# A change to a kernel

A Trainium2 kernel in raw Bass. Each change is traced through the code before it is run; then its result is given, and at the end why.

## The inputs

The reference program's inputs, by name, type and shape:

~~~text
L0_attn_x: float32 [8, 512, 128]
L0_attn_W_qkv: float32 [3072, 128]
L0_attn_b_qkv: float32 [3072]
L0_attn_W_o: float32 [128, 1024]
L0_attn_b_o: float32 [128]
L0_ffn_gate_w: float32 [8, 128]
L0_ffn_w_up: float32 [8, 256, 128]
L0_ffn_w_down: float32 [8, 128, 256]
L0_ffn_expert_bias: float32 [8]
L1_attn_Wq: float32 [128, 128]
L1_attn_Wk: float32 [128, 128]
L1_attn_Wv: float32 [128, 128]
L1_ffn_w_gate: float32 [352, 128]
L1_ffn_w_up: float32 [352, 128]
L1_ffn_w_down: float32 [128, 352]
~~~

## The kernel

This version passes the check below. Parts that the changes do not touch are left out, as marked.

~~~python
from contextlib import ExitStack
import concourse.bass as bass
from concourse import mybir
ALU = mybir.AluOpType
ACT = mybir.ActivationFunctionType
AX = mybir.AxisListType.X
F32 = mybir.dt.float32
F32R = mybir.dt.float32r
BF16 = mybir.dt.bfloat16
I32 = mybir.dt.int32
P = 128
def macaron_kernel(nc, x_in, W_qkv, b_qkv, W_o, b_o, gate_w, w_up, w_down, expert_bias,
                   Wq, Wk, Wv, f_gate, f_up, f_down, out, stages=("moe0", "attn0", "moe1", "ffn0", "attn1", "ffn1")):
    NB, S, D = x_in.shape
# ... lines 15 to 19 left out
    NPR = b_qkv.shape[0] // 3 // P
    DH = P // 2
# ... lines 22 to 31 left out
    with ctx:
# ... lines 33 to 69 left out
        at = 0
# ... lines 71 to 77 left out
        at = 0
        v = [carve(TPB * HD).rearrange("p (t n) -> p t n", n=HD) for _ in range(2)]
        prob = [carve(2 * ROWS[TPB]).rearrange("p (h n) -> p h n", h=2) for _ in range(2)]
        at = 0
# ... lines 82 to 100 left out
        xmax = sb("xmax", [P, S // BLK])
        xscale = sb("xscale", [P, S // BLK])
        xnudged = sb("xnudged", [P, S // BLK])
        xinv = sb("xinv", [P, S // BLK])
        a_max = [sb(f"a_max{i}", [P, 2]) for i in range(2)]
        a_sum = [sb(f"a_sum{i}", [P, 1]) for i in range(2)]
        a_inv = [sb(f"a_inv{i}", [P, 1]) for i in range(4)]
        r_ln = sb("r_ln", [P, TPB])
        q_twice = [sb(f"q_twice{i}", [P, 2, S], F32R) for i in range(2)]
        k_parts = [sb(f"k_parts{i}", [P, 2, S], F32R) for i in range(2)]
        q_lo = [sb(f"q_lo{i}", [P, S], F32R) for i in range(2)]
        nmax = [sb(f"nmax{i}", [P, 2 * TPB]) for i in range(2)]
        sums = [sb(f"sums{i}", [P, 2 * TPB]) for i in range(2)]
        rinv = [sb(f"rinv{i}", [P, 2 * TPB]) for i in range(2)]
        vscaled = [sb(f"vscaled{i}", [P, 2 * TPB, DH]) for i in range(2)]
        zT = [sb(f"zT{i}", [P, S]) for i in range(2)]
        mv = sb("mv", [P, TPB, 2])
        st6 = sb("st6", [P, TPB, 6])
        rstd = sb("rstd", [P, TPB])
        shift = sb("shift", [P, TPB])
        rstd_pow = sb("rstd_pow", [P, TPB])
        yn = sb("yn", [P, TPB, D])
        yT_hi = [sb(f"yT_hi{i}", [P, S], F32R) for i in range(2)]
        yT_lo = [sb(f"yT_lo{i}", [P, S], F32R) for i in range(2)]
        exp_l = sb("exp_l", [P, TPB, NE])
        den = sb("den", [P, TPB, NE])
        score = sb("score", [P, TPB, NE])
        biased = sb("biased", [P, TPB, NE])
        beats = sb("beats", [P, TPB, NE, NE])
        ties = sb("ties", [P, TPB, NE, NE])
        rank = sb("rank", [P, TPB, NE])
        wsel = sb("wsel", [P, TPB, NE])
        wrest = sb("wrest", [P, TPB, NE])
        w3 = sb("w3", [P, TPB, 3, NE], BF16)
        w3T = [sb(f"w3T{i}", [3 * NE, S], BF16) for i in range(2)]
        wb = [sb(f"wb{i}", [P, S]) for i in range(2)]
        tbuf = [sb(f"tbuf{i}", [P, S]) for i in range(3)]
        hbuf = [sb(f"hbuf{i}", [P, S]) for i in range(3)]
        oT = sb("oT", [P, S])
        load = sems("load", "x0 x up down gate bias qkv wo f w1")
        setup = sems("setup", "id_zero id consts tri pick mask tr hi lo pad fq bv bvc")
        done = sems("done", " ".join(stages))
        stored = sem("stored")
# ... lines 144 to 150 stand in the diff
        M = {}
        own = {}
        for name in stages:
            kind = name if name in kinds else name[:-1]
            if kind not in own:
                own[kind] = [sems(kind, kinds[kind]), 0]
            M[name] = own[kind][0] if name in kinds else tuple(own[kind])
            own[kind][1] += NPAIR
        def after(name):
            return done[stages[stages.index(name) - 1]]
        def alone(eng):
            eng.sem_inc(passed, 1)
        def weight_groups():
            flat_hi, flat_lo = (w[:, :, :].rearrange("p c n -> p (c n)") for w in (qkvT_hi, qkvT_lo))
            router = [([stage[0:NE, 2 * CH, :]], gateT_hi[:, :], gateT_lo[:, :], load["gate"], 16)]
            up = [([stage[:, 4 * g + k, :] for k in range(4)], upT_hi[:, 4 * g:4 * g + 4, :], upT_lo[:, 4 * g:4 * g + 4, :],
                   load["up"], 16) for g in range(CH // 4)]
            down = [([stage[:, CH + 4 * g + k, :] for k in range(4)], downT[:, 4 * g:4 * g + 4, :], None, load["down"], 16)
                    for g in range(CH // 4)]
            qkv = [([stage[:, Q0 + 4 * g + k, :] for k in range(4)], flat_hi[:, g * S:(g + 1) * S], flat_lo[:, g * S:(g + 1) * S],
                    load["qkv"], 48) for g in range(3 * NPR // 4)]
            wo = [([stage[:, O0 + 4 * g + k, :] for k in range(4)], woT[:, 4 * g:4 * g + 4, :], None, load["wo"], 16)
                  for g in range(NPR // 4)]
            fp4 = [([fstage[0:min(P, F - t * P), (w * FT + t) * P:(w * FT + t + 1) * P] for t in range(FT)], dst, None,
                    setup["fq"], QSTEPS) for w, dst in enumerate((fgT[:, :], fuT[:, :]))]
            fp4 += [([fstage[:, (2 * FT + t) * P:(2 * FT + t + 1) * P] for t in range(FT)], fdT[:, :, :], None,
                     setup["fq"], QSTEPS)]
            return router + up, down, qkv + wo, fp4
        QSTEPS = 10
        ACT_STEP = 6
        PARTS = [1 + CH // 4, CH // 4, 3 * NPR // 4 + NPR // 4, 3]
        def numbered(part):
            n0 = sum(PARTS[:part])
            return [(n0 + i, bank[7] if part == 3 else bank[(n0 + i) % 4], group)
                    for i, group in enumerate(weight_groups()[part])]
        Q0 = 2 * CH + 1
        O0 = Q0 + 3 * NPR
        MAGIC = 1.5 * 2.0 ** 22
        def quant_steps(vec, pool, y, val, exp, q, mx, sc, nud, inv):
            blocks = y.shape[1] // BLK
            yb, vb, eb, qb = (t.rearrange("p (b k) -> p b k", k=BLK) for t in (y, val, exp, q))
            wide = [P, blocks, BLK]
            over = lambda t: t[:, 0:blocks].rearrange("p (b a) -> p b a", a=1).broadcast_to(wide)
            return [
# ... lines 195 to 197 left out
                lambda: vec.reciprocal(inv[:, 0:blocks], nud[:, 0:blocks]),
                lambda: pool.tensor_tensor(vb, yb, over(inv), ALU.mult),
                lambda: vec.tensor_scalar(exp.bitcast(I32), val.bitcast(I32), 0x40800000, None, ALU.bitwise_and),
                lambda: nc.scalar.activation(exp, exp, ACT.Identity, scale=MAGIC / 2, bias=magic[:, :]),
                lambda: vec.tensor_tensor(val, val, exp, ALU.add),
                lambda: vec.tensor_tensor(val, val, exp, ALU.subtract),
# ... lines 204 to 253 left out
        def weights_tensor(pe, part):
            for n, b, (tiles, hi, lo, ready, count) in numbered(part):
                pe.wait_ge(ready, count)
                back = 1 if part == 3 else 4
                if n >= back:
                    pe.wait_ge(setup["hi"], n - back + 1)
                    if part < 3:
                        pe.wait_ge(setup["lo"], n - back + 1)
# ... lines 262 to 265 left out
        def weights_scalar(act, part):
            for n, b, (tiles, hi, lo, ready, count) in numbered(part):
                act.wait_ge(setup["tr"], n + 1)
                width = sum(t.shape[0] for t in tiles)
                nc.scalar.activation(hi, b[:, 0:width], ACT.Copy).then_inc(setup["hi"], 1)
        def weights_vector(dve, part):
            for n, b, (tiles, hi, lo, ready, count) in numbered(part):
                dve.wait_ge(setup["hi"], n + 1)
                width = sum(t.shape[0] for t in tiles)
                if lo is not None:
                    ins = nc.vector.tensor_tensor(lo, b[:, 0:width], hi.bitcast(F32), ALU.subtract)
                else:
                    ins = nc.vector.engine_nop()
                ins.then_inc(setup["lo"], 1)
# ... lines 280 to 294 left out
        def ln_stats(dve, s, T, n, links):
            for t in range(TPB):
                nc.vector.bn_stats(st6[:, t, :], x[:, T.tile(n, t), :]).then_inc(s["dch"], 1)
            for t in range(TPB):
                dve.wait_ge(s["dch"], T.of(links, n, t + 1))
                if t == 0:
                    dve.wait_ge(s["rstd"], T.of(1, n))
                    dve.wait_ge(s["yn"], T.of(TPB, n))
                alone(dve)
                nc.vector.bn_aggr(mv[:, t, :], st6[:, t, :]).then_inc(s["stat"], 1)
        def ln_norm(dve, s, T, n):
            dve.wait_ge(s["rstd"], T.of(1, n + 1))
            dve.wait_ge(s["yT"], T.of(1, n))
            for t in range(TPB):
                nc.vector.tensor_scalar(yn[:, t, :], x[:, T.tile(n, t), :], mv[:, t, 0:1], rstd[:, t:t + 1],
                                        ALU.subtract, ALU.mult).then_inc(s["yn"], 1)
        def ln_norm_scalar(act, s, T, n):
            act.wait_ge(s["rstd"], T.of(1, n + 1))
            act.wait_ge(s["yT"], T.of(1, n))
            for t in range(TPB):
                nc.scalar.activation(yn[:, t, :], x[:, T.tile(n, t), :], ACT.Identity, scale=rstd[:, t:t + 1],
                                     bias=shift[:, t:t + 1]).then_inc(s["yn"], 1)
        def ln_rstd(pool, s, T, n, rms=False, shifted=False):
            links = 6 if rms else 3 if shifted else 1
            k = 0
            def link(ins):
                nonlocal k
                k += 1
                ins.then_inc(s["pch"], 1)
                pool.wait_ge(s["pch"], T.of(links, n, k))
                alone(pool)
            pool.wait_ge(s["stat"], T.of(TPB, n + 1))
            pool.wait_ge(s["yn"], T.of(TPB, n))
            alone(pool)
            link(nc.gpsimd.tensor_scalar(rstd_pow[:, :], mv[:, :, 1], LN_EPS, None, ALU.add))
            if shifted:
                link(nc.gpsimd.tensor_tensor(rstd[:, :], rstd_pow[:, :], minus_half[:, :], ALU.pow))
                link(nc.gpsimd.tensor_tensor(shift[:, :], mv[:, :, 0], rstd[:, :], ALU.mult))
                nc.gpsimd.tensor_tensor(shift[:, :], shift[:, :], minus_one[:, :], ALU.mult).then_inc(s["rstd"], 1)
                return
            if not rms:
                nc.gpsimd.tensor_tensor(rstd[:, :], rstd_pow[:, :], minus_half[:, :], ALU.pow).then_inc(s["rstd"], 1)
# ... lines 337 to 342 left out
            nc.gpsimd.tensor_tensor(rstd[:, :], rstd_pow[:, :], r_ln[:, :], ALU.mult).then_inc(s["rstd"], 1)
        def following(name):
            i = stages.index(name) + 1
            if i == len(stages):
                return None
            s, base = M[stages[i]] if isinstance(M[stages[i]], tuple) else (M[stages[i]], 0)
            return s, Turn(0, 2, base), stages[i] if stages[i] in kinds else stages[i][:-1]
        def next_stats(dve, name, s, T, updated, count):
            dve.wait_ge(updated, count)
            dve.wait_ge(s["rstd"], T.of(1, 2))
            dve.wait_ge(s["yn"], T.of(TPB, 2))
            if following(name):
                s2, T2, kind = following(name)
                ln_stats(dve, s2, T2, 0, 8 if kind == "moe" else TPB)
        def next_rstd(pool, name, s, T):
            pool.wait_ge(s["yn"], T.of(TPB, 2))
            if following(name):
                s2, T2, kind = following(name)
                ln_rstd(pool, s2, T2, 0, rms=kind == "attn0", shifted=kind == "ffn")
        def next_norm_vector(dve, name, s, T):
            if following(name) and following(name)[2] != "ffn":
                dve.wait_ge(s["yT"], T.of(1, 2))
                ln_norm(dve, *following(name)[0:2], 0)
        def next_norm_scalar(act, name, s, T):
            if following(name) and following(name)[2] == "ffn":
                act.wait_ge(s["yT"], T.of(1, 2))
                ln_norm_scalar(act, *following(name)[0:2], 0)
        def next_quantise(eng, name, ks):
            if following(name) and following(name)[2] == "ffn":
                s2, T2, _ = following(name)
                for k in ks:
                    if k:
                        eng.wait_ge(s2["xq"], T2.of(QSTEPS, 0, k))
                    else:
                        eng.wait_ge(s2["yn"], T2.of(TPB, 1))
                    x_steps()[k]().then_inc(s2["xq"], 1)
        G = 2 * CH
        class Turn:
            def __init__(self, i, batches=2, base=0):
                self.i, self.batches, self.base = i, batches, base
            def at(self, per, k):
                return self.i * per + (self.base * per + k)
            def of(self, per, n, k=0):
                return self.at(per * self.batches, per * n + k)
            def tile(self, n, t=0):
                return self.i * (self.batches * TPB) + (n * TPB + t)
# ... lines 389 to 401 left out
        def moe_vector(dve, name):
            s, base = M[name]
            LINKS = 8
            def prep_lo(T, n):
                dve.wait_ge(s["hi"], T.at(2, n + 1))
                nc.vector.tensor_tensor(yT_lo[n % 2][:, :], bank[7][:, :], yT_hi[n % 2][:, :].bitcast(F32),
                                        ALU.subtract).then_inc(s["lo"], 1)
# ... lines 409 to 412 left out
            def prep_rank(T, n):
# ... lines 414 to 418 left out
                nc.vector.tensor_tensor(ties[:, :, :, :], bi, bj, ALU.is_equal).then_inc(s["dch"], 1)
                nc.vector.tensor_tensor(beats[:, :, :, :], bi, bj, ALU.is_gt).then_inc(s["dch"], 1)
                dve.wait_ge(s["dch"], T.at(2 * LINKS, base + 1))
                nc.vector.tensor_tensor(ties[:, :, :, :], ties[:, :, :, :], tr, ALU.mult).then_inc(s["dch"], 1)
                dve.wait_ge(s["dch"], T.at(2 * LINKS, base + 3))
                nc.vector.tensor_tensor(beats[:, :, :, :], beats[:, :, :, :], ties[:, :, :, :], ALU.add).then_inc(s["dch"], 1)
                dve.wait_ge(s["dch"], T.at(2 * LINKS, base + 4))
# ... lines 426 to 433 left out
            def add_out(T, n):
                dve.wait_ge(s["outT"], T.at(2, n + 1))
# ... lines 436 to 489 left out
        def moe_gpsimd(pool, name):
            s, base = M[name]
            STEPS = 6
            def prep(T, n):
# ... lines 494 to 503 left out
                alone(pool)
# ... lines 505 to 510 left out
                alone(pool)
# ... lines 512 to 514 left out
                alone(pool)
                link(nc.gpsimd.tensor_copy(w3[:, :, 0, :], wsel[:, :, :]))
                link(nc.gpsimd.tensor_tensor(wrest[:, :, :], wsel[:, :, :], w3[:, :, 0, :], ALU.subtract))
                alone(pool)
                link(nc.gpsimd.tensor_copy(w3[:, :, 1, :], wrest[:, :, :]))
                link(nc.gpsimd.tensor_tensor(wsel[:, :, :], wrest[:, :, :], w3[:, :, 1, :], ALU.subtract))
                alone(pool)
# ... lines 522 to 537 left out
        def moe_scalar(act, name):
            s, base = M[name]
            def prep_hi(T, n):
                act.wait_ge(s["yT"], T.at(2, n + 1))
                act.wait_ge(s["u"], T.at(G, max(0, (n - 1) * CH)))
                nc.scalar.activation(yT_hi[n % 2][:, :], bank[7][:, :], ACT.Copy).then_inc(s["hi"], 1)
# ... lines 544 to 547 left out
            def prep_w3T(T, n):
                act.wait_ge(s["w3Tp"], T.at(2, n + 1))
                act.wait_ge(s["bc"], T.at(2 * NE, max(0, (n - 1) * NE)))
                nc.scalar.activation(w3T[n % 2][:, :], bank[7][0:3 * NE, 0:S // 2].bitcast(BF16), ACT.Copy).then_inc(s["w3T"], 1)
            def bcast(T, e):
                act.wait_ge(s["bc"], T.at(2 * NE, e + 1))
                act.wait_ge(s["t"], T.at(G, max(0, CPE * (e - 1))))
                nc.scalar.activation(wb[e % 2][:, :], bank[5][:, :], ACT.Copy).then_inc(s["wb"], 1)
# ... lines 556 to 559 left out
            def evac(T, n):
                act.wait_ge(s["d"], T.at(G, (n + 1) * CH))
                act.wait_ge(s["outT"], T.at(2, n))
                nc.scalar.activation(oT[:, :], bank[3 + n % 2][:, :], ACT.Copy, scale=0.5).then_inc(s["oT"], 1)
# ... lines 564 to 600 left out
        def moe_tensor(pe, name):
            s, base = M[name]
            def prep_transpose(T, n):
                pe.wait_ge(s["yn"], T.at(2 * TPB, (n + 1) * TPB))
                pe.wait_ge(s["w3T"], T.at(2, n))
                for t in range(TPB):
                    last = nc.tensor.transpose(bank[7][:, t * P:(t + 1) * P], yn[:, t, :], ident[:, :])
                last.then_inc(s["yT"], 1)
            def prep_logits(T, n):
                pe.wait_ge(s["lo"], T.at(2, n + 1))
# ... lines 611 to 631 left out
            def up(T, g, first):
                n, c = g // CH, g % CH
                if c == 0:
                    pe.wait_ge(s["lo"], T.at(2, n + 1))
# ... lines 636 to 640 left out
            def down(T, g, first):
                n, c = g // CH, g % CH
                pe.wait_ge(s["h"], T.at(G, g + 1))
                if c == 0:
                    pe.wait_ge(s["oT"], T.at(2, before(n - 1, first)))
                nc.tensor.matmul(bank[3 + n % 2][:, :], downT[:, c, :], hbuf[g % G % 3][:, :], start=c == 0, stop=c == CH - 1)\
                    .then_inc(s["d"], 1)
            def out_transpose(T, n):
                pe.wait_ge(s["oT"], T.at(2, n + 1))
                pe.wait_ge(s["acc"], T.at(2, n))
                for t in range(TPB):
                    last = nc.tensor.transpose(bank[6][:, t * P:(t + 1) * P], oT[:, t * P:(t + 1) * P], ident[:, :])
                last.then_inc(s["outT"], 1)
            def body(T, first, last):
                for g in range(G):
                    for n, o in ((1, 0), (2, CH)):
                        if n == 2 and last:
                            continue
                        if g == o + 4:
                            prep_transpose(T, n)
                        if g == o + 7:
                            prep_logits(T, n)
                        if g == o + 13:
                            prep_w3(T, n)
                    up(T, g, first)
                    if g % CPE == CPE - 1 and (g + 1 < G or not last):
                        bcast(T, (g + 1) // CPE)
                    if g >= 2 or not first:
                        down(T, g - 2, first)
                    if g == 3 and not first:
                        out_transpose(T, -1)
                    if g == CH + 3:
                        out_transpose(T, 0)
                    if name == stages[0] and last and g == G - 4:
                        weights_tensor(pe, 3)
                if last:
                    down(T, G - 2, first)
                    down(T, G - 1, first)
                    out_transpose(T, 1)
            if name == stages[0]:
                pe.wait_ge(setup["id"], 2)
            else:
                pe.wait_ge(after(name), 1)
            for part, step in enumerate((prep_transpose, prep_logits, prep_w3)):
                if name == stages[0]:
                    weights_tensor(pe, part)
                step(Turn(0, 2, base), 0)
            if name == stages[0]:
                pe.wait_ge(setup["lo"], sum(PARTS[:3]))
                pe.wait_ge(setup["pick"], 3)
            bcast(Turn(0, 2, base), 0)
            steps(pe, 2, body, base)
        G0 = 2 * NPR
        T0 = 2 * TPB
        VG = 2 * TPB
# ... lines 696 to 704 stand in the diff
            def transposes(T, n, use):
                pe.wait_ge(s["yn"], T.of(TPB, n + 1))
                pe.wait_ge(s["misc"], use)
                for t in range(TPB):
                    last = nc.tensor.transpose(bank[7][:, t * P:(t + 1) * P], yn[:, t, :], ident[:, :])
                last.then_inc(s["yT"], 1)
            def v_group(T, n, j, use):
                t, half = j % TPB, j // TPB
                if j == 0:
                    pe.wait_ge(s["lo"], T.of(1, n + 1))
                pe.wait_ge(s["misc"], use)
                ts, hs = slice(t * P, (t + 1) * P), slice(half * S, (half + 1) * S)
                yh, yl = yT_hi[n % 2][:, ts], yT_lo[n % 2][:, ts]
                nc.tensor.matmul(bank[7][:, :], yh, qkvT_hi[:, 2, hs], start=True, stop=False)
                nc.tensor.matmul(bank[7][:, :], yh, qkvT_lo[:, 2, hs], start=False, stop=False)
                nc.tensor.matmul(bank[7][:, :], yl, qkvT_hi[:, 2, hs], start=False, stop=True).then_inc(s["vp"], 1)
            def project(T, g, c):
                n, p = g // NPR, g % NPR
# ... lines 723 to 732 stand in the diff
                nc.tensor.matmul(o, qkvT_hi[:, c, ws], yT_lo[n % 2][:, :], start=False, stop=False)
                nc.tensor.matmul(o, qkvT_lo[:, c, ws], yT_hi[n % 2][:, :], start=False, stop=True)\
                    .then_inc(s["pk" if c else "pq"], 1)
# ... lines 736 to 744 stand in the diff
                o = bank[c % 3][:, 0:S - kt * P]
                nc.tensor.matmul(o, k_parts[g % 2][:, h, ks], q_twice[g % 2][:, h, qs], start=True, stop=False)
                nc.tensor.matmul(o, k_parts[g % 2][HALF[h], h, ks], q_lo[g % 2][HALF[h], qs], start=False, stop=False)
                nc.tensor.matmul(o[:, 0:P], ident_bf[:, :], mask_kq[:, :], start=False, stop=True).then_inc(s["s"], 1)
            def attend(T, g, kt):
                pe.wait_ge(s["exp"], T.at(T0 * G0, T0 * g + 2 * kt + 2))
                if kt == 0:
                    pe.wait_ge(s["vs"], T.at(G0, g + 1))
                    pe.wait_ge(s["zc"], T.at(G0, g))
                for h in range(2):
                    last = nc.tensor.matmul(bank[5][h * DH:(h + 1) * DH, kt * P:S], vscaled[g % 2][:, 2 * kt + h, :],
                                            prob[g % 2][:, h, ROWS[kt]:ROWS[kt + 1]], start=kt == 0, stop=kt == TPB - 1)
                if kt == TPB - 1:
                    last.then_inc(s["z"], 1)
            def output(T, g):
                p = g % NPR
                pe.wait_ge(s["zc"], T.at(G0, g + 1))
                if p == 0:
                    pe.wait_ge(s["oT"], T.at(2, g // NPR))
                nc.tensor.matmul(bank[6][:, :], woT[:, p, :], zT[g % 2][:, :], start=p == 0, stop=p == NPR - 1)\
                    .then_inc(s["o"], 1)
            def out_transpose(T, n, use, split):
                pe.wait_ge(s["oT"], T.at(2, n + 1))
                pe.wait_ge(s["misc"], use)
                pe.wait_ge(s["lo"], T.at(2, split))
                for t in range(TPB):
                    last = nc.tensor.transpose(bank[7][:, t * P:(t + 1) * P], oT[:, t * P:(t + 1) * P], ident[:, :])
                last.then_inc(s["outT"], 1)
            def body(T, first, last_turn):
                use = 1 if first else 0
                def misc(k=1):
                    nonlocal use
                    use += k
                    return T.at(MISC, VG - 1 + use - k)
                for g in range(G0):
                    for m in range(T0):
                        scores(T, g, m, first)
                        if g == 0 and first:
                            v_group(T, 0, m, m)
                        if m == 1 and g == 2 and not first:
                            out_transpose(T, -1, misc(), 2)
                        if m == 1 and g == 1:
                            transposes(T, 1, misc(0))
                        if m == 1 and g == NPR + 1 and not last_turn:
                            transposes(T, 2, misc(0))
                        if m == 1 and g == NPR + 2:
                            out_transpose(T, 0, misc(), 2 if last_turn else 3)
                        if m == 0 and (g + 1 < G0 or not last_turn):
                            project(T, g + 1, 0)
                        if m == 2 and (g >= 2 or not first):
                            output(T, g - 2)
                        if m == 3 and (g + 1 < G0 or not last_turn):
                            project(T, g + 1, 1)
                        if m in (3, 6) and 3 <= g < 3 + VG // 2:
                            v_group(T, 1, 2 * (g - 3) + m // 6, misc())
                        if m in (3, 6) and NPR + 3 <= g < NPR + 3 + VG // 2 and not last_turn:
                            v_group(T, 2, 2 * (g - NPR - 3) + m // 6, misc())
                        if m >= T0 - TPB and (g >= 1 or not first):
                            attend(T, g - 1, m - (T0 - TPB))
                if last_turn:
                    output(T, G0 - 2)
                    for kt in range(TPB):
                        attend(T, G0 - 1, kt)
                    output(T, G0 - 1)
                    out_transpose(T, 1, misc(), 2)
                assert use == MISC + 1 - VG if last_turn else use == MISC
            pe.wait_ge(after("attn0"), 1)
            transposes(Turn(0), 0, 0)
            pe.wait_ge(load["w1"], 16 * 5)
            for p in range(NPR):
                last = nc.tensor.matmul(bank[p // 4][:, p % 4 * P:(p % 4 + 1) * P], bqk[:, p, 2:3].broadcast_to([P, P]),
                                        ident[:, :], start=p % 4 == 0, stop=p % 4 == 3, skip_group_check=True)
            last.then_inc(setup["bv"], 1)
            project(Turn(0), 0, 0)
            project(Turn(0), 0, 1)
            pe.wait_ge(setup["mask"], 2)
            pe.wait_ge(setup["bvc"], NPR // 4)
            steps(pe, 2, body)
        def attn0_vector(dve):
            s = M["attn0"]
            def split_y(T, n):
                dve.wait_ge(s["hi"], T.of(1, n + 1))
                nc.vector.tensor_tensor(yT_lo[n % 2][:, :], bank[7][:, :], yT_hi[n % 2][:, :].bitcast(F32), ALU.subtract)\
                    .then_inc(s["lo"], 1)
            def v_bias(T, n, j):
                t, half = j % TPB, j // TPB
                dve.wait_ge(s["vp"], T.of(VG, n, j + 1))
                if j == 0:
                    dve.wait_ge(s["vs"], T.at(G0, max(0, (n - 1) * NPR)))
                nc.vector.tensor_tensor(v[n % 2][:, t, half * S:(half + 1) * S], bank[7][:, :],
# ... lines 835 to 850 stand in the diff
            def tile_max(T, g, m):
                c = T0 * g + m
                dve.wait_ge(s["s"], T.at(T0 * G0, c + 1))
                nc.vector.tensor_reduce(nmax[g % 2][:, m:m + 1], bank[c % 3][:, 0:S - m // 2 * P], AX, ALU.max, negate=True)\
                    .then_inc(s["max"], 1)
            def inverse(T, g):
                dve.wait_ge(s["exp"], T.at(T0 * G0, T0 * (g + 1)))
                nc.vector.reciprocal(rinv[g % 2][:, :], sums[g % 2][:, :]).then_inc(s["inv"], 1)
            def add_out(T, n):
                dve.wait_ge(s["outT"], T.at(2, n + 1))
                xs = x[:, bass.ds(T.tile(n), TPB), :]
                nc.vector.tensor_tensor(xs, xs, bank[7][:, :].rearrange("p (t d) -> p t d", d=D), ALU.add)\
                    .then_inc(s["misc"], 1)
            def body(T, first, last_turn):
                for g in range(G0):
                    for m in range(T0):
                        tile_max(T, g, m)
                        if g == 0 and first:
                            v_bias(T, 0, m)
                        if m == 1:
                            if g >= 1 or not first:
                                inverse(T, g - 1)
                            if g == 0:
                                ln_stats(dve, s, T, 1, A_LINKS)
                            if g == NPR and not last_turn:
                                ln_stats(dve, s, T, 2, A_LINKS)
                            if g == NPR and last_turn:
                                next_stats(dve, "attn0", s, T, s["misc"], 1 + 2 * VG)
                        if m == 5 and g == 0:
                            ln_norm(dve, s, T, 1)
                        if m == 5 and g == NPR and not last_turn:
                            ln_norm(dve, s, T, 2)
                        if m == 5 and g == NPR and last_turn:
                            next_norm_vector(dve, "attn0", s, T)
                        if m == 3 and g == 1:
                            split_y(T, 1)
                        if m == 3 and g == NPR + 1 and not last_turn:
                            split_y(T, 2)
                        if m == 3 and g == NPR + 2:
                            add_out(T, 0)
                        if m == 3 and g == 2 and not first:
                            add_out(T, -1)
                        if g + 1 < G0 or not last_turn:
# ... lines 894 to 901 stand in the diff
                        if m in (4, 7) and 3 <= g < 3 + VG // 2:
                            v_bias(T, 1, 2 * (g - 3) + m // 7)
                        if m in (4, 7) and NPR + 3 <= g < NPR + 3 + VG // 2 and not last_turn:
                            v_bias(T, 2, 2 * (g - NPR - 3) + m // 7)
                if last_turn:
                    inverse(T, G0 - 1)
                    add_out(T, 1)
            dve.wait_ge(after("attn0"), 1)
            split_y(Turn(0), 0)
            dve.wait_ge(setup["bv"], 1)
            for h in range(NPR // 4):
                nc.vector.tensor_copy(bv[:, h * S:(h + 1) * S], bank[h][:, :]).then_inc(setup["bvc"], 1)
# ... lines 914 to 920 stand in the diff
            dve.wait_ge(s["misc"], NB * (1 + VG))
            nc.vector.engine_nop().then_inc(done["attn0"], 1)
        def attn0_scalar(act):
            s = M["attn0"]
            def round_y(T, n):
                act.wait_ge(s["yT"], T.of(1, n + 1))
                act.wait_ge(s["pk"], T.at(G0, max(0, (n - 1) * NPR)))
                nc.scalar.activation(yT_hi[n % 2][:, :], bank[7][:, :], ACT.Copy).then_inc(s["hi"], 1)
            def round_q(T, g, h):
# ... lines 930 to 939 stand in the diff
                                     bias=bqk[HALF[h], g % NPR, 1:2]).then_inc(s["hik"], 1)
            def exponent(T, g, m, first):
                c, kt, h = T0 * g + m, m // 2, m % 2
                act.wait_ge(s["max"], T.at(T0 * G0, c + 1))
                if m == 0:
                    act.wait_ge(s["z"], T.at(G0, before(g - 1, first)))
                nc.scalar.activation(prob[g % 2][:, h, ROWS[kt]:ROWS[kt + 1]], bank[c % 3][:, 0:S - kt * P], ACT.Exp,
                                     bias=nmax[g % 2][:, m:m + 1], accum_out=sums[g % 2][:, m:m + 1]).then_inc(s["exp"], 1)
            def copy_z(T, g, first):
                act.wait_ge(s["z"], T.at(G0, g + 1))
                act.wait_ge(s["o"], T.at(G0, before(g - 1, first)))
                nc.scalar.activation(zT[g % 2][:, :], bank[5][:, :], ACT.Copy).then_inc(s["zc"], 1)
            def evac(T, n):
                act.wait_ge(s["o"], T.at(G0, (n + 1) * NPR))
                act.wait_ge(s["outT"], T.at(2, n))
                nc.scalar.activation(oT[:, :], bank[6][:, :], ACT.Identity, bias=bo[:, :]).then_inc(s["oT"], 1)
            def body(T, first, last_turn):
                for g in range(G0):
                    for m in range(T0):
                        if m == 0 and (g >= 2 or not first):
                            copy_z(T, g - 2, first)
                        exponent(T, g, m, first)
                        if m == 6 and g == NPR and last_turn:
                            next_norm_scalar(act, "attn0", s, T)
                        if m == 2 and g == 1:
                            round_y(T, 1)
                        if m == 2 and g == NPR + 1 and not last_turn:
                            round_y(T, 2)
                        if g + 1 < G0 or not last_turn:
# ... lines 969 to 976 stand in the diff
                        if m == 5 and g == NPR + 1:
                            evac(T, 0)
                        if m == 5 and g == 1 and not first:
                            evac(T, -1)
                if last_turn:
                    copy_z(T, G0 - 2, first)
                    copy_z(T, G0 - 1, first)
                    evac(T, 1)
            act.wait_ge(after("attn0"), 1)
# ... lines 986 to 997 stand in the diff
                    pool.wait_ge(s["misc"], T.at(MISC, 2 * VG if g else VG if first else VG - 1))
                vp = v[g // NPR][:, :, g % NPR * P:(g % NPR + 1) * P].rearrange("p t (h d) -> p t h d", d=DH)
                ri = rinv[g % 2][:, :].rearrange("p (t h a) -> p t h a", h=2, a=1).broadcast_to([P, TPB, 2, DH])
                nc.gpsimd.tensor_tensor(vscaled[g % 2][:, :, :].rearrange("p (t h) d -> p t h d", h=2), vp, ri, ALU.mult)\
                    .then_inc(s["vs"], 1)
            def body(T, first, last_turn):
# ... lines 1004 to 1015 stand in the diff
        LAG = 3
        CHAIN = QSTEPS
        POOL_STEPS = (5, 10)
        def chain_at(T, j, k):
            return T.at(CHAIN * JF // 2, j // 2 * CHAIN + k)
        def h_steps(j):
            b = j % 2
            product = lambda: nc.vector.tensor_tensor(f_h[b], bank[2 + b][:, 0:F], f_sg[b], ALU.mult)
            return [product] + quant_steps(nc.vector, nc.gpsimd, f_h[b], f_v[b], f_e[b], f_q[b][:, 0:F],
                                           bmax[b], bscale[b], bnudged[b], binv[b])
        def x_steps():
            y = yn[:, :, :].rearrange("p t d -> p (t d)")
            return quant_steps(nc.vector, nc.gpsimd, y, f_xv, f_xe, f_x, xmax, xscale, xnudged, xinv)
        def ffn_vector(dve, name):
            s, base = M[name]
            def x_step(T, n, k):
                if k:
                    dve.wait_ge(s["xq"], T.of(QSTEPS, n, k))
                else:
                    dve.wait_ge(s["yn"], T.of(TPB, n + 1))
                x_steps()[k]().then_inc(s["xq"], 1)
            def h_step(T, j, k, first):
                if k:
                    dve.wait_ge(s[f"hc{j % 2}"], chain_at(T, j, k))
                if k == 2 and (j >= 2 or not first):
                    dve.wait_ge(s["hq"], T.at(JF, j - 1))
                h_steps(j)[k]().then_inc(s[f"hc{j % 2}"], 1)
            def add_out(T, j):
                dve.wait_ge(s["o"], T.at(JF, j + 1))
                xs = x[:, T.tile(0, j), :]
                nc.vector.scalar_tensor_tensor(xs, bank[5 + j % 2][:, 0:D], 0.5, xs, ALU.mult, ALU.add).then_inc(s["acc"], 1)
            def body(T, first, last):
                for j in range(JF + LAG + 1 if last else JF):
                    n, t = j // TPB + 1, j % TPB
                    follows = j < JF and not (last and n == 2)
                    if not last and t == TPB - 2:
                        ln_stats(dve, s, T, n + 1, F_LINKS)
                    if last and j == TPB + 1:
                        next_stats(dve, name, s, T, s["acc"], Turn(0, 2, base).of(TPB, 1))
                    if last and j == TPB + 3:
                        next_norm_vector(dve, name, s, T)
                    if j < JF:
# ... lines 1058 to 1124 left out
        def ffn_scalar(act, name):
            s, base = M[name]
            def copy_x(T, n):
                act.wait_ge(s["yT"], T.of(1, n + 1))
                act.wait_ge(s["u"], T.at(JF, max(0, (n - 1) * TPB)))
                nc.scalar.activation(f_xT[n % 2], bank[7][:, :], ACT.Copy).then_inc(s["xT"], 1)
# ... lines 1131 to 1141 left out
            def copy_h(T, j, first):
# ... lines 1143 to 1145 left out
                nc.scalar.activation(f_qT[j % 2], bank[4][:, 0:FT * P].rearrange("p (c t) -> p c t", c=FT), ACT.Copy)\
# ... lines 1147 to 1169 left out
        def ffn_tensor(pe, name):
            s, base = M[name]
            def transpose_x(T, n):
# ... lines 1173 to 1176 left out
                last.then_inc(s["yT"], 1)
# ... lines 1178 to 1219 left out
        def attn1_tensor(pe):
            s = M["attn1"]
            def transpose_y(T, n):
                pe.wait_ge(s["yn"], T.of(TPB, n + 1))
                pe.wait_ge(s["vc"], T.of(1, n))
                for t in range(TPB):
                    last = nc.tensor.transpose(bank[7][:, t * P:(t + 1) * P], yn[:, t, :], ident[:, :])
                last.then_inc(s["yT"], 1)
            def project(T, n, c):
                pe.wait_ge(s["yc"], T.of(1, n + 1))
                pe.wait_ge(s["kc" if c else "qc"], T.of(1, n))
                nc.tensor.matmul(bank[5 + c][:, :], wqk1[:, c, :], a_y[n % 2], start=True, stop=True)\
                    .then_inc(s["pk" if c else "pq"], 1)
# ... lines 1233 to 1238 left out
            def scores(T, j, first):
# ... lines 1240 to 1243 left out
                if j >= 2 or not first:
                    pe.wait_ge(s["exp"], T.at(J1, j - 1))
# ... lines 1246 to 1250 left out
            def transpose_p(T, j, first):
                pe.wait_ge(s["exp"], T.at(J1, j + 1))
# ... lines 1253 to 1291 left out
        def attn1_vector(dve):
            s = M["attn1"]
            def copy_k(T, n):
                dve.wait_ge(s["pk"], T.of(1, n + 1))
# ... lines 1296 to 1305 left out
            def inverse(T, j):
                dve.wait_ge(s["exp"], T.at(J1, j + 1))
                nc.vector.reciprocal(a_inv[j % 4][:, :], a_sum[j % 2][:, :]).then_inc(s["inv"], 1)
            def add_out(T, j):
                dve.wait_ge(s["inv"], T.at(J1, j + 1))
# ... lines 1311 to 1346 left out
        def attn1_scalar(act):
            s = M["attn1"]
            def copy_y(T, n):
                act.wait_ge(s["yT"], T.of(1, n + 1))
                nc.scalar.activation(a_y[n % 2], bank[7][:, :], ACT.Copy).then_inc(s["yc"], 1)
            def copy_q(T, n):
                act.wait_ge(s["pq"], T.of(1, n + 1))
                nc.scalar.activation(a_q[n % 2], bank[5][:, :], ACT.Copy).then_inc(s["qc"], 1)
            def exponent(T, j, first):
                b = j % 2
                act.wait_ge(s["max"], T.at(J1, j + 1))
                if j >= 2 or not first:
                    act.wait_ge(s["pt"], T.at(J1, j - 1))
                    act.wait_ge(s["inv"], T.at(J1, j - 1))
                w = (j % TPB + 1) * P
                nc.scalar.activation(a_p[b][:, 0:w], bank[b][:, 0:w], ACT.Exp, scale=SCALE, bias=a_max[b][:, 1:2],
                                     accum_out=a_sum[b][:, :]).then_inc(s["exp"], 1)
            def copy_p(T, j, first):
# ... lines 1365 to 1368 left out
                nc.scalar.activation(a_pT[j % 2][:, 0:w, :], bank[2 + j % 2][:, 0:w * P].rearrange("p (t d) -> p t d", d=P),
                                     ACT.Copy).then_inc(s["ptc"], 1)
            def body(T, first, last):
                for j in range(J1 + 2 if last else J1):
                    n, qt = j // TPB + 1, j % TPB
                    if j < J1:
# ... lines 1375 to 1377 left out
                        if not (last and n == 2):
                            if qt == 1:
                                copy_y(T, n)
                            if qt == 2:
                                copy_q(T, n)
# ... lines 1383 to 1388 left out
            copy_q(Turn(0), 0)
# ... lines 1390 to 1411 left out
        def _(pool):
            setup_gpsimd(pool)
            for name in stages:
                if name.startswith("moe"):
                    moe_gpsimd(pool, name)
                if name == "attn0":
# ... lines 1418 to 1423 left out
        def _(act):
            for name in stages:
                if name.startswith("moe"):
                    moe_scalar(act, name)
                if name == "attn0":
# ... lines 1429 to 1434 left out
        def _(dve):
            pad_vector(dve)
            for name in stages:
                if name.startswith("moe"):
                    moe_vector(dve, name)
                if name == "attn0":
# ... lines 1441 to 1446 left out
        def _(pe):
            for name in stages:
                if name.startswith("moe"):
                    moe_tensor(pe, name)
                if name == "attn0":
# ... lines 1452 to 1478 left out
~~~

## The check

Each version is built for the chip and then run in the instruction-level simulator with its race detector on. The run must end, and the outputs must be finite and agree with the reference within bounds. A version can fail by a data race, a semaphore race, a deadlock, NaN or inf, wrong values, a read of memory that it has not written, or a refusal by the build. The simulator fills memory that was never written with NaN and refuses most reads of bytes that still belong to an earlier tile. The race detector takes semaphore waits and drains, with what follows from them, as order. Queue order serves between TensorE's matmuls and transposes, except in the row-tile case below; on another engine it does not order a compute instruction's write after an earlier compute instruction's read, whatever the distance. It also counts as data races, when nothing orders them, two engines on one PSUM bank and 32-partition quadrant, reads included; two matmuls from different row tiles of one tiling mode into one bank and quadrant; and two Pool instructions in which different Q7 cores both read or both write the same 16 partitions, the cores being counted from each operand's start partition. A wait on an engine's compute instruction covers its earlier compute instructions. Most reads of SBUF or PSUM bytes last written under another tensor's name are refused, padding included.

## Change 1, to the kernel above

~~~diff
--- before.py
+++ after.py
@@ -144,7 +144,7 @@
         passed = sem("passed")
         kinds = {
             "moe": "stat dch pch rstd yn yT hi lo logit expl pden srec pool redu rank w3 w3Tp w3T u t h d bc wb acc oT outT",
-            "attn0": "dch stat pch rstd yn yT hi lo vp misc pq pk hiq hik loq lok s max exp inv vs z zc o oT outT",
+            "attn0": "dch stat pch rstd yn yT hi lo vp misc pq pk hiq hik loq lok twice s max exp inv vs z zc o oT outT",
             "ffn": "dch stat pch rstd yn yT xq xT g sg u hc0 hc1 hq hT hTc o acc pad",
             "attn1": "dch stat pch rstd yn yT yc pq qc pk kc pv vc s m max exp inv pt ptc o acc",
         }
@@ -696,9 +696,8 @@
         assert VG == T0
         A_LINKS = TPB
         HALF = [slice(0, DH), slice(DH, P)]
-        QN, KN = 3, 2
-        ACT_Q, ACT_K = (1, 2, 5), (3, 4)
-        DVE_Q, DVE_K = (2, 3, 3), (5, 6)
+        ACT_Q, ACT_K = (1, 2), (3, 4)
+        DVE_Q, DVE_K = (2, 3), (5, 6)
         MISC = 2 * (1 + VG)
         def attn0_tensor(pe):
             s = M["attn0"]
@@ -723,10 +722,9 @@
                 if p == 0 and c == 0:
                     pe.wait_ge(s["lo"], T.of(1, n + 1))
                 if c:
-                    pe.wait_ge(s["lok"], T.at(KN * G0, KN * g))
+                    pe.wait_ge(s["lok"], T.at(2 * G0, 2 * g))
                 else:
-                    pe.wait_ge(s["loq"], T.at(QN * G0, QN * g))
-                    pe.wait_ge(s["hiq"], T.at(QN * G0, QN * g))
+                    pe.wait_ge(s["loq"], T.at(2 * G0, 2 * g))
                 ws = slice(p * P, (p + 1) * P)
                 o = bank[3 + c][:, :]
                 nc.tensor.matmul(o, qkvT_hi[:, c, ws], yT_hi[n % 2][:, :], start=True, stop=False)
@@ -736,9 +734,9 @@
             def scores(T, g, m, first):
                 kt, h = m // 2, m % 2
                 if m == 0:
-                    pe.wait_ge(s["hiq"], T.at(QN * G0, QN * (g + 1)))
-                    pe.wait_ge(s["loq"], T.at(QN * G0, QN * (g + 1)))
-                    pe.wait_ge(s["lok"], T.at(KN * G0, KN * (g + 1)))
+                    pe.wait_ge(s["loq"], T.at(2 * G0, 2 * (g + 1)))
+                    pe.wait_ge(s["twice"], T.at(2 * G0, 2 * (g + 1)))
+                    pe.wait_ge(s["lok"], T.at(2 * G0, 2 * (g + 1)))
                 c = T0 * g + m
                 pe.wait_ge(s["exp"], T.at(T0 * G0, last_use(c, T0 * G0, first)))
                 ks, qs = slice(kt * P, (kt + 1) * P), slice(kt * P, S)
@@ -835,16 +833,13 @@
                                         bv[:, half * S:(half + 1) * S], ALU.add).then_inc(s["misc"], 1)
             def rest_q(T, g, h):
                 hs = HALF[h]
-                dve.wait_ge(s["hiq"], T.at(QN * G0, QN * g + h + 1))
+                dve.wait_ge(s["hiq"], T.at(2 * G0, 2 * g + h + 1))
                 nc.vector.scalar_tensor_tensor(q_lo[g % 2][hs, :], bank[3][hs, :], bqk[hs, g % NPR, 0:1],
                                                q_twice[g % 2][hs, h, :].bitcast(F32), ALU.add, ALU.subtract)\
                     .then_inc(s["loq"], 1)
-            def copy_q(T, g):
-                dve.wait_ge(s["hiq"], T.at(QN * G0, QN * g + 2))
-                nc.vector.tensor_copy(q_twice[g % 2][HALF[0], 1, :], q_twice[g % 2][HALF[1], 1, :]).then_inc(s["loq"], 1)
             def rest_k(T, g, h):
                 hs = HALF[h]
-                dve.wait_ge(s["hik"], T.at(KN * G0, KN * g + h + 1))
+                dve.wait_ge(s["hik"], T.at(2 * G0, 2 * g + h + 1))
                 nc.vector.scalar_tensor_tensor(k_parts[g % 2][HALF[1 - h], h, :], bank[4][hs, :], bqk[hs, g % NPR, 1:2],
                                                k_parts[g % 2][hs, h, :].bitcast(F32), ALU.add, ALU.subtract)\
                     .then_inc(s["lok"], 1)
@@ -894,8 +889,6 @@
                             for h in range(2):
                                 if m == DVE_Q[h]:
                                     rest_q(T, g + 1, h)
-                            if m == DVE_Q[2]:
-                                copy_q(T, g + 1)
                             for h in range(2):
                                 if m == DVE_K[h]:
                                     rest_k(T, g + 1, h)
@@ -914,7 +907,6 @@
             dve.wait_ge(setup["bvc"], NPR // 4)
             rest_q(Turn(0), 0, 0)
             rest_q(Turn(0), 0, 1)
-            copy_q(Turn(0), 0)
             rest_k(Turn(0), 0, 0)
             rest_k(Turn(0), 0, 1)
             steps(dve, 2, body)
@@ -930,10 +922,6 @@
                 act.wait_ge(s["pq"], T.at(G0, g + 1))
                 nc.scalar.activation(q_twice[g % 2][HALF[h], h, :], bank[3][HALF[h], :], ACT.Identity,
                                      bias=bqk[HALF[h], g % NPR, 0:1]).then_inc(s["hiq"], 1)
-            def copy_q(T, g):
-                act.wait_ge(s["hiq"], T.at(QN * G0, QN * g + 1))
-                nc.scalar.activation(q_twice[g % 2][HALF[1], 0, :], q_twice[g % 2][HALF[0], 0, :], ACT.Copy)\
-                    .then_inc(s["hiq"], 1)
             def round_k(T, g, h):
                 act.wait_ge(s["pk"], T.at(G0, g + 1))
                 nc.scalar.activation(k_parts[g % 2][HALF[h], h, :], bank[4][HALF[h], :], ACT.Identity,
@@ -969,8 +957,6 @@
                             for h in range(2):
                                 if m == ACT_Q[h]:
                                     round_q(T, g + 1, h)
-                            if m == ACT_Q[2]:
-                                copy_q(T, g + 1)
                             for h in range(2):
                                 if m == ACT_K[h]:
                                     round_k(T, g + 1, h)
@@ -986,12 +972,16 @@
             round_y(Turn(0), 0)
             round_q(Turn(0), 0, 0)
             round_q(Turn(0), 0, 1)
-            copy_q(Turn(0), 0)
             round_k(Turn(0), 0, 0)
             round_k(Turn(0), 0, 1)
             steps(act, 2, body)
         def attn0_gpsimd(pool):
             s = M["attn0"]
+            def copy_q(T, g):
+                for h in range(2):
+                    pool.wait_ge(s["hiq"], T.at(2 * G0, 2 * g + h + 1))
+                    alone(pool)
+                    nc.gpsimd.tensor_copy(q_twice[g % 2][HALF[1 - h], h, :], q_twice[g % 2][HALF[h], h, :]).then_inc(s["twice"], 1)
             def scale_v(T, g, first):
                 pool.wait_ge(s["inv"], T.at(G0, g + 1))
                 if g % NPR == 0:
@@ -1004,12 +994,15 @@
                 for g in range(G0):
                     if g == 0:
                         ln_rstd(pool, s, T, 1, rms=True)
+                    if g + 1 < G0 or not last_turn:
+                        copy_q(T, g + 1)
                     scale_v(T, g, first)
                     if g == NPR - 1 and not last_turn:
                         ln_rstd(pool, s, T, 2, rms=True)
                     if g == NPR - 1 and last_turn:
                         next_rstd(pool, "attn0", s, T)
             pool.wait_ge(after("attn0"), 1)
+            copy_q(Turn(0), 0)
             steps(pool, 2, body)
         F_LINKS = TPB
         JF = 2 * TPB
~~~

### Trace

1. The diff, hunk by hunk.
- Hunk 1: new semaphore `twice` in the `attn0` set.
- Hunk 2: `QN, KN` removed; `ACT_Q` becomes (1, 2), `DVE_Q` becomes (2, 3).
- Hunk 3: `project` waits on `lok`/`loq` at `2 * g`; the `hiq` wait for c = 0 is dropped. Banks 3 and 4.
- Hunk 4: `scores` at m = 0 waits on `loq`, `twice`, `lok` at `2 * (g + 1)`; the `hiq` wait is dropped.
- Hunk 5: `rest_q`, `rest_k` count in twos; the VectorE `copy_q` is removed.
- Hunks 6 and 7: its calls in the body and prologue are removed.
- Hunks 8 to 10: the ScalarE `copy_q` and its two calls are removed.
- Hunk 10, second part: a new GpSimd `copy_q` with two `tensor_copy` on `q_twice` (F32R), each incrementing `twice`.
- Hunk 11: it is called for g + 1 before `scale_v(T, g)`, and for g = 0 in the prologue.

2. Counts. `P = 128`, `DH = 64`, so `HALF` is partitions 0-63 and 64-127. The names `last_use` and `before` and the size TPB are in lines left out. Per group, `hiq` now gets 2 (two `round_q`), `loq` 2 (two `rest_q`), `twice` 2. Within the first turn, group 0: `rest_q` waits for `hiq` 1 and 2; Pool waits for `hiq` 1 and 2; `scores` waits for `loq` 2, `twice` 2, `lok` 2. Group 5: `hiq` 11 and 12, `twice` 12. Per turn the stride is `2 * G0`. The body copies groups 1 to G0, and group G0 waits on `T.at(2*G0, 2*G0 + h + 1)`, which equals group 0 of the next turn. On the last turn `g + 1 < G0 or not last_turn` skips it on Pool as on ScalarE. The counts agree on every trip. `KN` was 2, so `lok` and `hik` are unchanged.

3. Waits that go with the removed blocks: `hiq` at `QN*g + 2` (VectorE copy), `hiq` at `QN*g + 1` (ScalarE copy), and the two `hiq` waits on TensorE. Does `project(T, g, 0)` still overwrite `bank[3]` only after its readers of group g-1? It waits for `loq >= 2g`, which is `rest_q(g-1, 1)`. That instruction waited for `hiq >= 2(g-1) + 2`, both `round_q` reads. Both ScalarE reads and both VectorE reads are covered. `scores` reads the `round_q` halves of `q_twice`; `loq >= 2(g+1)` implies `hiq >= 2(g+1)`, so the dropped wait is replaced.

4. Two engines on bank 3: `rest_q(h=0)` reads quadrants 0-1 while `round_q(h=1)` may read quadrants 2-3. Different quadrants, so the check's bank rule is not met; `rest_q(h=1)` waits for `hiq` 2g+2.

5. Write after read, Pool side. Pool writes `q_twice[g % 2][HALF[1-h], h, :]`, last read by `scores(g-2)`. Pool waits for `hiq` 2g+h+1, so `round_q(g, h)`, which waited for `pq >= g + 1`, the last matmul of `project(g, 0)`. That is issued at m = 0 of group g-1, behind all `scores(g-2)` matmuls, and the Trainium skill, "TensorE: Matmul & The Clock Gate", states that matmuls start and end in program order. This closes.

6. Write after read, ScalarE side. `round_q(g+2, h)` overwrites what Pool read in `copy_q(g)`. It waits for `pq` of `project(g+2, 0)`, issued in group g+1, after the TensorE wait `twice >= 2(g+1)` at the head of `scores(g)`. The Pool reads are therefore complete. `rest_q` only reads `q_twice[hs, h]`, the same SBUF bytes Pool reads, and two SBUF reads by different engines do not conflict.

7. Deadlock? Pool order in a turn: `ln_rstd(1)` at g = 0, `copy_q(g+1)`, `scale_v(g)`. `copy_q(1)` needs `round_q(1, 0..1)` at ScalarE m = 1, 2 of group 0, which need `project(1, 0)` at TensorE m = 0 of group 0, needing only `loq` 2 and `twice` 2 from the prologues. `scores(g+1)` needs `copy_q(g+1)`, behind `scale_v(g-1)`, which waits for `inv >= g`, from `inverse(g-1)` at VectorE m = 1 of group g. That does not depend on group g+1. `ln_rstd(1)` needs `ln_stats` at VectorE m = 1 of group 0, which needs only `scores(0, 0..1)`. `ln_rstd(2)` after `scale_v(NPR-1)` needs `ln_stats` at g = NPR, m = 1; `scores(NPR)` needs `copy_q(NPR)`, issued before `scale_v(NPR-1)`. The `misc` wait in `scale_v(0)` needs the eight `v_bias` of group 0, and `copy_q(1)` stands ahead of it. No cycle appears.

8. Legality of the new operands. Both are SBUF, which GpSimd may touch. The dtype is F32R on both sides, the starts are 0 and 64. The Trainium skill does not say that a GpSimd copy with different input and output start partitions, or with F32R operands, is refused. This point stays open and is not decided by the printed lines. Values: the source is already F32R-written by `round_q`, and the copy fills the same halves as before under the same name `q_twice`.

9. Neighbours on GpSimd: the two copies against each other. The check counts two Pool instructions in which different Q7 cores both read, or both write, the same 16 partitions, cores counted from each operand's start partition.
- h = 0 reads partitions 0-63 (start 0, cores 0-3) and writes 64-127 (start 64, cores 0-3).
- h = 1 reads 64-127 (cores 0-3) and writes 0-63 (cores 0-3).
The read sets are disjoint, and so are the write sets. A read of one against a write of the other falls on different columns (h = 0 against h = 1). This pair closes.

10. Neighbours: `copy_q(g+1)` against `scale_v(g)`. `scale_v` reads `v` and `rinv` and writes `vscaled` on all 128 partitions from start 0, so partitions 64-79 go to core 4, 80-95 to core 5, up to core 7. Copy h = 1 reads partitions 64-79 with core 0, since its input starts at 64. Different cores read the same 16 partitions. Copy h = 0 writes 64-79 with core 0 while `scale_v` writes them with core 4. The rule is stated in partitions, not bytes. Is the pair ordered? Between them stands `pool.wait_ge(s["inv"], T.at(G0, g + 1))`. For g = 0 that is `inverse(0)`, after `exp` of group 0, after `scores(0)`, which waited for `twice >= 2` only. `copy_q(1)` brings `twice` to 3 and 4, and nothing before `scale_v(0)` waits for those. The `misc` wait traces to `v_group` in group 0, likewise behind `twice` 2. No Pool line waits on `twice`. `alone(pool)` is `eng.sem_inc(passed, 1)`, an increment that waits for nothing and is no drain. The Trainium skill, "GPSIMD Engine Reference", warns that consecutive Pool instructions are not a barrier between cores. The pair is unordered.

11. An earlier pair exists. The prologue `copy_q(0)` is followed by `ln_rstd(pool, s, T, 1, rms=True)`, whose first `tensor_scalar` reads `mv` and writes `rstd_pow` on 128 partitions from start 0. Its `stat` wait traces to VectorE after `tile_max(0, 1)`, after `scores(0)` and `twice >= 2`, so that pair is ordered. The final `rstd` write of `ln_rstd(1)` has no Pool wait before `copy_q(1)`; `hiq` 3 does not follow from `rstd`. That write (core 4 on 64-79) meets copy h = 0 (core 0 on 64-79) unordered, on the first body trip.

12. Weighing. Counts, bank 3 reuse, `q_twice` reuse and progress all close. A build refusal of the partition-shifted F32R Pool copy is possible but not shown. The unordered Pool pairs of steps 10 and 11 hold on every schedule, from group 0 of the first turn. The forecast is a data race between the new Pool copies and their 128-partition Pool neighbours.

Verdict before the run: it fails with a data race (chance of passing: 17 in 100).

### Result

The version failed with a data race.

~~~text
RaceCondition: Serialization hazard (Pool instruction with Q7 core 4 writing SBUF partitions 64-79 then Pool instruction with Q7 core 0 writing SBUF partitions 64-79): the earlier instruction is Pool instruction #124 and engine Pool is only synchronized with Pool instructions through #123 when the current instruction issues; two Q7 cores both reading, or both writing, the same 16 SBUF partitions at the same time can corrupt data and hang the Pool engine (seen on trn2 hardware). Make the Pool engine wait for the earlier instruction's completion before it issues the current one.
Earlier instruction:
I-410 :  PL TensorTensor out=[dt.float32@rstd_set:[[4, 128], [1, 4]]] in=[dt.float32@rstd_pow_set:[[4, 128], [1, 4]], dt.float32@r_ln_set:[[4, 128], [1, 4]]] op=AluOpType.mult  update:S[attn0_rstd]++1
Current instruction:
I-413 :  PL TensorCopy out=[dt.float32r@q_twice1_set+65536:[[1024, 64], [1, 512]]] in=[dt.float32r@q_twice1_set:[[1024, 64], [1, 512]]]  update:S[attn0_twice]++1
~~~

## Trying a fix

Step 11 found it: instruction #124 is the last `rstd` write of `ln_rstd(1)`, core 4 on partitions 64-79, against the h = 0 copy into `q_twice1`, core 0. Step 10's `scale_v` pairs need ordering too. Pool must await completion on both sides of each copy group.

~~~diff
--- before.py
+++ after.py
@@ -983,4 +983,5 @@
                     alone(pool)
                     nc.gpsimd.tensor_copy(q_twice[g % 2][HALF[1 - h], h, :], q_twice[g % 2][HALF[h], h, :]).then_inc(s["twice"], 1)
+                pool.wait_ge(s["twice"], T.at(2 * G0, 2 * (g + 1)))
             def scale_v(T, g, first):
                 pool.wait_ge(s["inv"], T.at(G0, g + 1))
@@ -993,13 +994,14 @@
             def body(T, first, last_turn):
                 for g in range(G0):
+                    if g + 1 < G0 or not last_turn:
+                        pool.wait_ge(s["vs"], T.at(G0, g))
+                        copy_q(T, g + 1)
                     if g == 0:
                         ln_rstd(pool, s, T, 1, rms=True)
-                    if g + 1 < G0 or not last_turn:
-                        copy_q(T, g + 1)
-                    scale_v(T, g, first)
                     if g == NPR - 1 and not last_turn:
                         ln_rstd(pool, s, T, 2, rms=True)
                     if g == NPR - 1 and last_turn:
                         next_rstd(pool, "attn0", s, T)
+                    scale_v(T, g, first)
             pool.wait_ge(after("attn0"), 1)
             copy_q(Turn(0), 0)
~~~

Each copy group now starts after `vs` reaches g, which covers `scale_v(g-1)` and any `ln_rstd` queued ahead of it, and ends with a wait for its own `twice` count. The moved `ln_rstd` calls could stall progress, but their statistics come at m = 1, before `attend` needs `vs`, and `copy_q(1)` needs no new `rstd`. A fault hidden behind the first remains possible, yet a pass is likely. Chance of passing: 85 in 100.

The patched version passed the check.

The run confirms that the patched order satisfies the check; it was not run on a chip. The patch cures the fault. Only `ln_rstd(1)`, moved behind `copy_q(1)`, needs the `twice` wait; elsewhere the waits that follow it, on `stat`, `inv` or `hiq`, already lead back to that count, so it adds no order there. "Step 10's `scale_v` pairs need ordering too" is false, as `inv` ordered them. "Each copy group now starts after `vs` reaches g" misses the prologue. No hunk was tested alone.

## Why change 1 failed

The rule, from the check, counts partitions and takes each operand's cores from its own start partition. Before the change, the Pool work after that `rstd` write was `scale_v`, also from partition 0, so the cores matched and no wait was needed. The message says that such a pair can corrupt data and hang Pool on trn2. The Trainium skill, "GPSIMD Engine Reference", says that consecutive Pool instructions are no barrier between cores.

The trace in hindsight. Step 11 decided it: it named the pair reported. Step 10 is false in its conclusion: `inverse(0)` runs at VectorE m = 1 of group 1, as step 7 places it, behind `tile_max(1, 0)`, which waits for `scores(1, 0)` and so for `twice` >= 4. The `inv` wait in `scale_v(0)` therefore already orders `copy_q(1)` before it, and likewise for later groups, so step 12 is wrong to count that pair. Step 7's two lists with "only" are short, since `scores` at m = 0 also waits for `lok`, and `ln_stats` also waits for `rstd` and `yn`, but its conclusion stands. The result settles step 8: the build accepted the F32R partition-shifted Pool copy. The reverse pair, `scale_v(g)` then `copy_q(g + 2)`, which the trace did not name, is what the patched version's `vs` wait orders: `hiq` leads back to `project(g + 2, 0)`, ahead of `attend(g, 0)`, which is where TensorE waits for that `vs`. That pair alone was not run.

To carry over. When a GpSimd instruction is added, compare the start partitions of its operands with those of the Pool instructions before and after it. Where different Q7 cores, counted from those starts, both read or both write the same 16 partitions, a wait, directly or through other engines, or an explicit drain must cover the earlier instruction's completion before the later one issues, even where the tensors differ.
